# A change to a kernel

A Trainium2 kernel in raw Bass. Each change is traced through the code before it is run; then its result is given, and at the end why.

## The inputs

From the reference program:

~~~python
kernel_name = 'mk_decoder_postln_d1_seqx_r8_1d619e'
~~~

The reference program's inputs, by name, type and shape:

~~~text
x: float32 [4, 256, 128]
ctx_1024: float32 [4, 256, 128]
L0_attn_w_qkv: float32 [128, 384]
L0_attn_b_qkv: float32 [384]
L0_attn_w_out: float32 [128, 128]
L0_attn_b_out: float32 [128]
L0_xattn_Wq: float32 [128, 128]
L0_xattn_bq: float32 [128]
L0_xattn_Wk: float32 [128, 128]
L0_xattn_bk: float32 [128]
L0_xattn_Wv: float32 [128, 128]
L0_xattn_bv: float32 [128]
L0_xattn_Wo: float32 [128, 128]
L0_xattn_bo: float32 [128]
L0_ffn_router_w: float32 [16, 128]
L0_ffn_gate_up_w: float32 [16, 128, 256]
L0_ffn_down_w: float32 [16, 128, 128]
L0_ffn_shared_gate_w: float32 [256, 128]
L0_ffn_shared_up_w: float32 [256, 128]
L0_ffn_shared_down_w: float32 [128, 256]
~~~

## The kernel

This version passes the check below. Parts that the changes do not touch are left out, as marked.

~~~python
from contextlib import ExitStack
import numpy as np
import concourse.bass as bass
from concourse import mybir
F32 = mybir.dt.float32
F32R = mybir.dt.float32r
BF16 = mybir.dt.bfloat16
U32 = mybir.dt.uint32
ALU = mybir.AluOpType
ACT = mybir.ActivationFunctionType
AX = mybir.AxisListType
B, S, D, H, HD = 4, 256, 128, 16, 8
WINDOW = 128
HALF = WINDOW // 2
N_TOK = B * S
P = 128
NT = S // P
E, TOP_K, F = 16, 2, 128
NSH = 2
NE = E + NSH
EPS = 1e-5
SCALE = float(HD) ** -0.5
BAND = P + HALF
MASKED = -1e30
NJ = 2 * B
NPART = 3
KS_ROWS, KT_ROWS = 72, 75
AHEAD = 22
VW = 32
TWO_ONES = 1.0 + 16256.0 / 8388608.0
ONES0, ONES_ROWS = 64, 32
CH = S
CT = CH // P
NC = N_TOK // CH
PT_RING, W_RING = 8, 9
NS = 4
GU_RING = 4
SPLIT0, SPLIT_STEP = 68, 4
POOL_OF_4 = 2
BAND_LAG = 1
W_AHEAD = 8
DOWN_LAG = 6
PART_LAG = 2
LATE_RING = 8
FULL_RING = 6
GU_CH = 2 * 2 * F
MOE0 = NJ * H
EARLY0, EARLY_STEP, EARLY = 105, 1, 23
LAST = MOE0 + NC * NE - EARLY + 14
SPLIT_DOWN0, DOWN_CH = MOE0 - 15, 2
THREE = range(EARLY, NC * NE - 2)
BQ, BK, BV, XQ, XQS, XK, XKS, XV = range(8)
WQ, WQS, WK, WKS, WV, WO = range(6)
def is_local(j):
    return j < B
LOCAL_AT = {"q": -49, "q_hi": -47, "q_mid": -44, "k_stack": -40, "q_stack": -40, "v": -20, "neg_max": -7, "nm_turn": -5, "o_even": 14,
            "o_odd": 18, "norm0": 20, "norm1": 22, "o_turn": 24, "proj": 26, "ln": 27, "y_turn": 29}
CROSS_AT = {"k": -50, "k_hi": -47, "k_mid": -45, "k_stack": -40, "q": -34, "q_hi": -33, "q_mid": -32, "q_stack": -32, "v": -29,
            "neg_max": -7, "nm_turn": -6, "o_even": 13, "o_odd": 18, "norm0": 20, "norm1": 22, "o_turn": 24,
            "proj": 26, "ln": 28, "y_turn": 30, "route": 31, "gates": 33, "w_turn": 35}
BLOCK_AT = {0: {"v": -3}, 1: {"v": -17}, 2: {"q": -55, "q_hi": -53, "q_mid": -50, "k_stack": -45, "q_stack": -45},
            3: {"k_stack": -31, "q_stack": -31}}
LAST_AT = {"o_odd": 16, "norm0": 17, "norm1": 20, "o_turn": 21, "proj": 22, "ln": 25, "y_turn": 26, "route": 28,
           "gates": 36, "w_turn": 41}
MOVED = {("act", "cross", "o_even"): 1, ("act", "cross", "route"): 1, ("act", "last", "o_odd"): 1,
         ("act", "last", "q_hi"): -1, ("dve", "last", "gates"): -1, ("dve", "last", "ln"): -1,
         ("dve", "last", "norm1"): -1}
PV_LAG = 6
WARM = 16
def tasks_at(n, engine="pe"):
    out = []
    for j in range(NJ):
        at = {**(LOCAL_AT if is_local(j) else CROSS_AT), **BLOCK_AT.get(j, {}), **(LAST_AT if j == NJ - 1 else {})}
        kind = "last" if j == NJ - 1 else "local" if is_local(j) else "cross"
        out += [(name, j) for name, d in at.items() if n == H * j + d + MOVED.get((engine, kind, name), 0)]
    return out
STEPS = range(-60, LAST)
A_TASKS = [t for n in STEPS for t in tasks_at(n) if t[0] in ("q", "k", "v", "nm_turn")]
K_ORDER = [j for n in STEPS for name, j in tasks_at(n) if name == ("q" if is_local(j) else "k")]
E_TASKS = [t for n in STEPS for t in tasks_at(n) if t[0] in ("norm0", "norm1", "o_turn", "proj", "y_turn", "route",
                                                             "w_turn")]
def unit_step(m):
    return EARLY0 + EARLY_STEP * m if m < EARLY else MOE0 + m - EARLY
def unit_at(n):
    found = [m for m in range(EARLY) if unit_step(m) == n] if n < MOE0 else [n - MOE0 + EARLY]
    return found[0] if found else None
def weigh_step(g):
    return 4 * g + PV_LAG if g < 4 * NJ - 1 else MOE0
def pool_bands(pair):
    return pair % 4 < POOL_OF_4
def bands_by_pool(pairs):
    return sum(pool_bands(pair) for pair in range(pairs))
TANH_LAST = 127
def expert_order(i):
    return (E + i) if i < NSH else i - NSH
def decoder_layer(nc, t, scratch_parts, scratch_w, out):
    ctx = ExitStack()
    with ctx:
        def sb(name, shape, dt=F32):
            return ctx.enter_context(nc.sbuf_tensor(name, shape, dt))
        def sem(name):
            return ctx.enter_context(nc.semaphore(name))
        def bank(name):
            return ctx.enter_context(nc.psum_tensor(name, [P, 512], F32))
        xT, ctxT = sb("xT", [P, N_TOK]), sb("ctxT", [P, N_TOK])
        x_tok = sb("x_tok", [P, B * NT, D])
        w_attn = sb("w_attn", [P, 4, D])
        w_cross = sb("w_cross", [P, 6, D])
        bias = sb("bias", [P, 8])
        out_bias = sb("out_bias", [P, 2, D])
        cos_t, sin_t = sb("cos_t", [P, S]), sb("sin_t", [P, S])
        ident = sb("ident", [P, P])
        ident_b = sb("ident_b", [P, P], BF16)
        band = sb("band", [P, NT * BAND], BF16)
        iota = sb("iota", [P, E])
        w_router = sb("w_router", [P, E])
        w_gu = sb("w_gu", [P, GU_RING, GU_CH])
        w_gu_hi = sb("w_gu_hi", [P, NE * 2 * F], F32R)
        w_gu_lo = sb("w_gu_lo", [P, NE * 2 * F], F32R)
        w_down = sb("w_down", [P, NE, D])
        half_neg = sb("half_neg", [P, NT])
        full = [sb("q_full", [P, S]), sb("k_full", [P, S])]
        rope = [sb("q_rope", [P, 2, S]), sb("k_rope", [P, 2, S])]
        rest = [sb("q_rest", [P, S]), sb("k_rest", [P, S])]
        parts = [sb("q_parts", [P, NPART, S], BF16), sb("k_parts", [P, NPART, S], BF16)]
        q_stack = [sb(f"q_stack{i}", [P, H, S], BF16) for i in range(NS)]
        k_stack = [sb(f"k_stack{i}", [P, H, S], BF16) for i in range(NS)]
        v_ones = [sb(f"v_ones{i}", [P, NT, H, VW]) for i in range(3)]
        row_max = [sb(f"row_max{i}", [P, NT, H]) for i in range(2)]
        nm_rest = sb("nm_rest", [P, 2, NT, H])
        nm = sb("nm", [P, NT, NPART, H], BF16)
        nm_t = sb("nm_t", [NPART * H, S], BF16)
        probs = sb("probs", [P, PT_RING, NT * S])
        oT = sb("oT", [P, 4, S])
        denom = sb("denom", [P, H])
        o_tok = sb("o_tok", [P, NT, D])
        oT_n = sb("oT_n", [P, S])
        z = sb("z", [P, NT, D])
        stats, mean_var = sb("stats", [P, NT, 6]), sb("mean_var", [P, NT, 2])
        var_eps, rstd = sb("var_eps", [P, NT]), sb("rstd", [P, NT])
        y1 = x_tok
        y1_res = xT[:, :].rearrange("p (n d) -> p n d", d=D)
        y1T = sb("y1T", [P, N_TOK])
        y2 = ctxT[:, :].rearrange("p (n d) -> p n d", d=D)
        y2T = y1T
        y2T_hi, y2T_lo = sb("y2T_hi", [P, N_TOK], F32R), sb("y2T_lo", [P, N_TOK], F32R)
        logits = sb("logits", [P, NT, E])
        top, top_at = sb("top", [P, NT, 8]), sb("top_at", [P, NT, 8], U32)
        top_f = sb("top_f", [P, NT, 8])
        gate_e, gate_s = sb("gate_e", [P, NT, TOP_K]), sb("gate_s", [P, NT, TOP_K])
        pick = sb("pick", [P, NT, E])
        w_full = sb("w_full", [P, NT, E])
        wT = sb("wT", [E, S])
        w_bc = [stack[:, h:h + 2, :].rearrange("p h s -> p (h s)").bitcast(F32)
                for stack, first in ((q_stack[0], 8), (k_stack[0], 4)) for h in range(first, H, 2)]
        downT = w_bc.pop()
        spare = q_stack[0][:, 0:8, :].rearrange("p h s -> p (h s)").bitcast(F32).rearrange("p (a b c) -> p a b c",
                                                                                          a=2, b=2)
        silu, h_raw = spare[:, 0], spare[:, 1]
        h_full = sb("h_full", [P, FULL_RING, CH])
        h_hi, h_lo = [stack[:, :, :].rearrange("p h s -> p (h s)").bitcast(F32R).rearrange("p (r c) -> p r c", c=CH)
                      for stack in (q_stack[3], k_stack[3])]
        routed_down = [stack[:, :, :].rearrange("p h s -> p (h s)").bitcast(F32R).rearrange("p (e d) -> p e d", d=D)
                       for stack in (q_stack[1], k_stack[1])]
        shared_down = [stack[:, 0:2 * NSH, :].rearrange("p h s -> p (h s)").bitcast(F32R).rearrange(
            "p (e d) -> p e d", d=D) for stack in (q_stack[2], k_stack[2])]
        spare = k_stack[0][:, 0:4, :].rearrange("p h s -> p (h s)").bitcast(F32).rearrange("p (a n d) -> p a n d",
                                                                                          a=2, d=D)
        z3, y3 = spare[:, 0], spare[:, 1]
        stats3, mean_var3 = sb("stats3", [P, CT, 6]), sb("mean_var3", [P, CT, 2])
        var_eps3, rstd3 = sb("var_eps3", [P, CT]), sb("rstd3", [P, CT])
        half_neg3 = sb("half_neg3", [P, CT])
        ps_s = [bank("ps_s0"), bank("ps_s1")]
        ps_t = [bank("ps_t0"), bank("ps_t1")]
        ps_o = [bank("ps_o0"), bank("ps_o1")]
        ps_a, ps_e = bank("ps_a"), bank("ps_e")
        ld_first, ld_v, ld_cross, ld_tok = sem("ld_first"), sem("ld_v"), sem("ld_cross"), sem("ld_tok")
        ld_x = sem("ld_x")
        masks_ready = sem("masks_ready")
        ld_gu, ld_route, ld_down = [sem(f"ld_gu{i}") for i in range(GU_RING)], sem("ld_route"), sem("ld_down")
        ones_made, cols_fixed = sem("ones_made"), sem("cols_fixed")
        res_ready = sem("res_ready")
        a_filled, e_filled = sem("a_filled"), sem("e_filled")
        roped = [sem("q_roped"), sem("k_roped")]
        full_ready = [sem("q_full_ready"), sem("k_full_ready")]
        hi_ready = [sem("q_hi"), sem("k_hi")]
        rest_ready = [sem("q_rest_ready"), sem("k_rest_ready")]
        mid_ready = [sem("q_mid_ready"), sem("k_mid_ready")]
        lo_ready = [sem("q_lo"), sem("k_lo")]
        scr_written = [sem("q_scr"), sem("k_scr")]
        stacked = [[sem(f"{x}_stacked{i}") for i in range(NS)] for x in "qk"]
        half_stacked = [sem("q_half_stacked"), sem("k_half_stacked")]
        v_ready = sem("v_ready")
        s_scored, max_ready = sem("s_scored"), sem("max_ready")
        nm_ready, nm_turned = sem("nm_ready"), sem("nm_turned")
        nm_stacked = [sem(f"nm_stacked{i}") for i in range(2)]
        t_scored, exp_done = sem("t_scored"), sem("exp_done")
        banded = sem("banded")
        pv_done, o_out = sem("pv_done"), sem("o_out")
        o_norm, o_turned, z_ready = sem("o_norm"), sem("o_turned"), sem("z_ready")
        var_ready, rstd_ready, y_ready = sem("var_ready"), sem("rstd_ready"), sem("y_ready")
        yT_ready, y2_split = sem("yT_ready"), sem("y2_split")
        y1_res_ready = sem("y1_res_ready")
        logits_ready = sem("logits_ready")
        top_ready, gate_exp, w_ready, wT_ready = sem("top_ready"), sem("gate_exp"), sem("w_ready"), sem("wT_ready")
        w_scr = sem("w_scr")
        w_bc_ready = [sem(f"w_bc_ready{i}") for i in range(W_RING)]
        gu_split = sem("gu_split")
        wd_hi, wd_lo = sem("wd_hi"), sem("wd_lo")
        h_hi_ready, h_lo_ready = sem("h_hi_ready"), sem("h_lo_ready")
        gu_done, silu_done, gu_read = sem("gu_done"), sem("silu_done"), sem("gu_read")
        h_ready, down_done = sem("h_ready"), sem("down_done")
        down_out_T, down_turned = sem("down_out_T"), sem("down_turned")
        var3_ready, rstd3_ready, y3_ready = sem("var3_ready"), sem("rstd3_ready"), sem("y3_ready")
        stored = sem("stored")
        dve_step = sem("dve_step")
        pool_step = sem("pool_step")
        def tok(b):
            return slice(b * S, (b + 1) * S)
        def a_turn(name, j):
            return A_TASKS.index((name, j))
        def e_turn(name, j):
            return E_TASKS.index((name, j))
        def turn_of(side, j):
            return K_ORDER.index(j) if side else j
        def sides_with_q(j):
            return (0, 1) if is_local(j) and j > 1 else (0,)
        def parts_of(side, j):
            if j == 1:
                return probs[:, side, 0:NPART * S // 2].bitcast(BF16).rearrange("p (a s) -> p a s", a=NPART)
            return parts[side]
        def score_of(j, i):
            return i % 8 // 4, 4 * (i // 8) + i % 4
        def q_cols(j, kt):
            return (HALF * kt, BAND) if is_local(j) else (0, S)
        def routed(m):
            return (m // NE) * E + max(0, m % NE - NSH)
        def in_parts(m):
            return m in THREE
        def part_turn(m):
            return m - THREE.start
        def down_part(side, e, count=1):
            part, at = (routed_down, e) if e < E else (shared_down, e - E)
            return part[side][:, at:at + count, :]
        def down_split_at(n):
            k = n - SPLIT_DOWN0
            return k if 0 <= k < NE // DOWN_CH else None
        def full_free(eng, m):
            prev = m - FULL_RING
            if prev >= 0 and in_parts(prev):
                eng.wait_ge(h_lo_ready, part_turn(prev) + 1)
            elif prev >= 0:
                eng.wait_ge(down_done, prev + 1)
        def gu_bank(m):
            return ps_s[m % 2] if m < EARLY else (ps_t + ps_s)[(m - EARLY) % 4]
        def bank_before(m):
            before = [k for k in range(m) if gu_bank(k) is gu_bank(m)]
            return before[-1] if before else None
        def gate_up_of(m):
            return gu_bank(m)[:, 0:CH], gu_bank(m)[:, CH:2 * CH]
        def down_out(c):
            return (ps_a, ps_o[0], ps_o[1], ps_a)[c][:, 0:CT * D]
        def scratch_rows(j, side):
            flat = scratch_parts[j, side].rearrange("a p t -> (a p t)")
            return flat.rearrange("(r n) -> r n", n=H * S)
        def halves(j):
            return (slice(0, H // 2), slice(H // 2, H)) if j == 0 or j >= B else (slice(0, H),)
        def write_q(eng, j):
            eng.wait_ge(lo_ready[0], j + 1)
            eng.wait_ge(mid_ready[0], j + 1)
            dst = scratch_rows(j, 0).rearrange("(a d) (h t) -> a (d h) t", a=NPART, h=H)
            eng.dma_start(dst.rearrange("a p t -> p a t"), parts_of(0, j)[:, :, :]).then_inc(scr_written[0], 16)
        def write_k(eng, j):
            rows = scratch_rows(j, 1).rearrange("(d b) (h t) -> b d h t", b=NPART, h=H)
            for b, ready in enumerate((hi_ready, mid_ready, lo_ready)):
                eng.wait_ge(ready[1], turn_of(1, j) + 1)
                eng.dma_start(rows[b], parts_of(1, j)[:, b, :]).then_inc(scr_written[1], 16)
        def stack_rows(side, j, heads):
            dst = (q_stack, k_stack)[side][j % NS][0:KS_ROWS, heads, :].rearrange("p h t -> p (h t)")
            src = scratch_rows(j, side).rearrange("r (h t) -> r h t", h=H)[:, heads, :].rearrange("r h t -> r (h t)")
            return dst, src
        def stack_sem(side, j, heads):
            return half_stacked[side] if heads.stop < H else stacked[side][j % NS]
        def read_q(eng, j, heads):
            if j >= NS:
                eng.wait_ge(t_scored, H * (j - NS + 1))
            eng.wait_ge(scr_written[0], 16 * (j + 1))
            dst, src = stack_rows(0, j, heads)
            eng.dma_start(dst, src.unsqueeze(1).to_broadcast([NPART * HD, NPART, src.shape[1]])
                          ).then_inc(stack_sem(0, j, heads), 16)
        def read_k(eng, j, heads):
            if j >= NS:
                eng.wait_ge(t_scored, H * (j - NS + 1))
            else:
                eng.wait_ge(ones_made, j + 1)
            eng.wait_ge(scr_written[1], 16 * NPART * (turn_of(1, j) + 1))
            dst, src = stack_rows(1, j, heads)
            rows = NPART * HD
            for a in range(NPART):
                eng.dma_start(dst[rows * a:rows * (a + 1)], src).then_inc(stack_sem(1, j, heads), 16)
        block = ctx.enter_context(nc.Block())
        @block.sync
        def _(sp):
            sp.dma_start(w_attn[:, 0:2], t["w_attn"][:, 0:2]).then_inc(ld_first, 16)
            sp.dma_start(w_attn[:, 2:4], t["w_attn"][:, 2:4]).then_inc(ld_v, 16)
            sp.dma_start(xT[:, S:N_TOK], t["xT"][:, S:N_TOK]).then_inc(ld_x, 16)
            sp.dma_start(x_tok[:], t["x"].rearrange("(n p) d -> p n d", p=P)).then_inc(ld_tok, 16)
            sp.dma_start(out_bias[:], t["out_bias"].partition_broadcast(P)).then_inc(ld_tok, 16)
            for n in STEPS:
                for name, j in tasks_at(n, "sp"):
                    if name == "q_mid" and is_local(j):
                        write_k(sp, j)
                    if name == "q_mid" and j == 1:
                        read_k(sp, 0, halves(0)[1])
                    if name == "q_mid" and j > 1:
                        write_q(sp, j)
                    if name == "k_mid":
                        write_k(sp, j)
                    if name == "k_stack":
                        if j in (2, 3):
                            sp.wait_ge(nm_stacked[j % 2], 16)
                        read_k(sp, j, slice(0, H) if j else halves(0)[0])
                    if name == "q_stack" and j:
                        for heads in halves(j):
                            read_q(sp, j, heads)
                    if name == "q_stack" and j == 2:
                        sp.dma_start(w_cross[:], t["w_cross"]).then_inc(ld_cross, 16)
                        sp.dma_start(ctxT[:], t["ctxT"]).then_inc(ld_cross, 16)
                        sp.dma_start(cos_t[:], t["cos"]).then_inc(ld_cross, 16)
                        sp.dma_start(sin_t[:], t["sin"]).then_inc(ld_cross, 16)
                        sp.dma_start(w_router[:], t["w_router"]).then_inc(ld_route, 16)
                        sp.dma_start(iota[:], t["iota"]).then_inc(ld_route, 16)
                for k in range(NE // 2):
                    if n == SPLIT0 + SPLIT_STEP * (k - GU_RING) + 1:
                        if k >= GU_RING:
                            sp.wait_ge(gu_split, 2 * (k - GU_RING + 1))
                        sp.dma_start(w_gu[:, k % GU_RING, :],
                                     t["w_gu"][:, k * GU_CH:(k + 1) * GU_CH]).then_inc(ld_gu[k % GU_RING], 16)
                        if k == 0:
                            sp.dma_start(w_down[:], t["w_down"]).then_inc(ld_down, 16)
                unit = unit_at(n)
                if unit is not None:
                    for m in (range(W_AHEAD) if unit == 0 else [unit + W_AHEAD - 1]):
                        if m >= NC * NE or m % NE < NSH:
                            continue
                        r = routed(m)
                        c = m // NE
                        sp.wait_ge(w_scr, 16 * (c + 1))
                        if r == 0:
                            sp.wait_ge(t_scored, H * (NJ - 3))
                        if r >= W_RING:
                            prev = r - W_RING
                            sp.wait_ge(h_ready, prev + 1)
                        sp.dma_start(w_bc[r % W_RING],
                                     scratch_w[expert_order(m % NE), c * CH:(c + 1) * CH].partition_broadcast(P)
                                     ).then_inc(w_bc_ready[r % W_RING], 16)
                    for c in range(NC):
                        if unit == NE * (c + 1) + DOWN_LAG + 5:
                            sp.wait_ge(y3_ready, c + 1)
                            sp.dma_start(out[c * CH:(c + 1) * CH, :].rearrange("(n p) d -> p n d", p=P),
                                         y3[:]).then_inc(stored, 16)
            sp.wait_ge(stored, 16 * NC)
        @block.tensor
        def _(pe):
            def first_scores(j, i):
                unit = H * j + i
                qt, pair = score_of(j, i)
                k0, width = q_cols(j, qt)
                dst = ps_s[unit % 2]
                if i == 0 and j == 0:
                    pe.wait_ge(half_stacked[0], 16)
                    pe.wait_ge(half_stacked[1], 16 * NPART)
                if i == 0 and j >= B:
                    pe.wait_ge(half_stacked[0], 16 * (j - B + 2))
                    pe.wait_ge(stacked[1][j % NS], 16 * NPART * (j // NS + 1))
                if i == (0 if 0 < j < B else 8):
                    pe.wait_ge(stacked[0][j % NS], 16 * (j // NS + 1))
                    if j < B:
                        pe.wait_ge(stacked[1][j % NS], 16 * NPART * (j // NS + 1))
                if unit >= 2:
                    pe.wait_ge(max_ready, unit - 1)
                if is_local(j):
                    if unit == 0:
                        pe.wait_ge(masks_ready, 3)
                    pe.matmul(dst[:, 0:2 * width],
                              ident_b[:, :],
                              band[:, qt * BAND:(qt + 1) * BAND].unsqueeze(1).to_broadcast([P, 2, BAND]),
                              start=True, stop=False, skip_group_check=True)
                for k in range(2):
                    h = 2 * pair + k
                    last = pe.matmul(dst[:, k * width:(k + 1) * width],
                                     q_stack[j % NS][0:KS_ROWS, h, qt * P:(qt + 1) * P],
                                     k_stack[j % NS][0:KS_ROWS, h, k0:k0 + width],
                                     start=not is_local(j), stop=True, skip_group_check=True)
                last.then_inc(s_scored, 1)
            def second_scores(j, h):
                unit = H * j + h
                dst = ps_t[unit % 2]
                if h == 0:
                    pe.wait_ge(nm_stacked[j % 2], 16 * (j // 2 + 1))
                if unit >= 2:
                    pe.wait_ge(exp_done, unit - 1)
                width = q_cols(j, 0)[1]
                on_band = is_local(j) and not pool_bands(unit // 2)
                if on_band:
                    pe.matmul(dst[:, 0:NT * width], ident_b[:, :], band[:, :], start=True, stop=False,
                              skip_group_check=True)
                for kt in range(NT):
                    q0 = q_cols(j, kt)[0]
                    last = pe.matmul(dst[:, kt * width:(kt + 1) * width],
                                     k_stack[j % NS][0:KT_ROWS, h, kt * P:(kt + 1) * P],
                                     q_stack[j % NS][0:KT_ROWS, h, q0:q0 + width],
                                     start=not on_band, stop=True, skip_group_check=True)
                last.then_inc(t_scored, 1)
            def weigh_values(j, g):
                pe.wait_ge(exp_done, H * j + 4 * g + 4)
                if is_local(j) and bands_by_pool(2 * (4 * j + g) + 2):
                    pe.wait_ge(banded, bands_by_pool(2 * (4 * j + g) + 2))
                if g == 0:
                    pe.wait_ge(v_ready, j + 1)
                if g % 2 == 0 and j >= 1:
                    pe.wait_ge(o_out, 2 * (j - 1) + g // 2 + 1)
                for kt in range(NT):
                    q0, width = q_cols(j, kt)
                    for c in range(4):
                        h = 4 * g + c
                        col = (g % 2) * S + q0
                        last = pe.matmul(ps_o[g // 2][32 * c:32 * c + VW, col:col + width],
                                         v_ones[j % 3][:, kt, h, :],
                                         probs[:, (H * j + h) % PT_RING, kt * width:(kt + 1) * width],
                                         start=(kt == 0), stop=(kt == NT - 1), skip_group_check=True)
                last.then_inc(pv_done, 1)
            def turn_a(name, j):
                k = a_turn(name, j)
                if k:
                    last, i = A_TASKS[k - 1]
                    if last == "q" and is_local(i):
                        pe.wait_ge(full_ready[0], i + 1)
                        pe.wait_ge(full_ready[1], turn_of(1, i) + 1)
                    elif last == "q":
                        pe.wait_ge(roped[0], i - B + 1)
                    elif last == "k":
                        pe.wait_ge(roped[1], i - B + 1)
                    elif last == "v":
                        pe.wait_ge(v_ready, i + 1)
                    else:
                        pe.wait_ge(nm_turned, i + 1)
            def turn_e(name, j):
                k = e_turn(name, j)
                if k:
                    last, i = E_TASKS[k - 1]
                    if last in ("norm0", "norm1"):
                        pe.wait_ge(o_norm, 2 * i + int(last[-1]) + 1)
                    elif last == "o_turn":
                        pe.wait_ge(o_turned, i + 1)
                    elif last == "proj":
                        pe.wait_ge(z_ready, i + 1)
                    elif last == "y_turn" and is_local(i):
                        pe.wait_ge(yT_ready, i + 1)
                    elif last == "y_turn":
                        pe.wait_ge(y2_split, i - B + 1)
                    elif last == "route":
                        pe.wait_ge(logits_ready, i - B + 1)
                    else:
                        pe.wait_ge(wT_ready, i - B + 1)
            def task(name, j):
                b = j % B
                if name in ("q", "k"):
                    turn_a(name, j)
                    if is_local(j):
                        if j == 0:
                            pe.wait_ge(ld_first, 48)
                        if j == 1:
                            pe.wait_ge(ld_x, 16)
                        pairs = [(w_attn[:, 0, :], xT), (w_attn[:, 1, :], xT)]
                    elif name == "q":
                        pe.wait_ge(yT_ready, b + 1)
                        pairs = [(w_cross[:, WQ, :], y1T), (w_cross[:, WQS, :], y1T)]
                    else:
                        pe.wait_ge(ld_cross, 64)
                        pairs = [(w_cross[:, WK, :], ctxT), (w_cross[:, WKS, :], ctxT)]
                    for k, (w, src) in enumerate(pairs):
                        dst = ps_o[j][:, 0:S] if k and j < 2 else ps_a[:, k * S:(k + 1) * S]
                        last = pe.matmul(dst, w, src[:, tok(b)], start=True, stop=True)
                    last.then_inc(a_filled, 1)
                elif name == "v":
                    turn_a(name, j)
                    if j == 0:
                        pe.wait_ge(ld_v, 16)
                    src, w = (xT, w_attn[:, 2, :]) if is_local(j) else (ctxT, w_cross[:, WV, :])
                    for kt in range(NT):
                        at = b * S + kt * P
                        last = pe.matmul(ps_a[:, kt * D:(kt + 1) * D], src[:, at:at + P], w, start=True, stop=True)
                    last.then_inc(a_filled, 1)
                elif name == "nm_turn":
                    turn_a(name, j)
                    pe.wait_ge(nm_ready, j + 1)
                    for qt in range(NT):
                        last = pe.transpose(ps_a[0:NPART * H, :].bitcast(BF16)[:, qt * P:(qt + 1) * P],
                                            nm[:, qt].rearrange("p a h -> p (a h)"), ident_b[:, :])
                    last.then_inc(a_filled, 1)
                elif name in ("norm0", "norm1"):
                    turn_e(name, j)
                    qt = int(name[-1])
                    pe.wait_ge(o_out, 2 * j + 2)
                    for g in range(4):
                        last = pe.transpose(ps_e[:, g * P:(g + 1) * P], oT[:, g, qt * P:(qt + 1) * P], ident[:, :])
                    last.then_inc(e_filled, 1)
                elif name == "o_turn":
                    turn_e(name, j)
                    for qt in range(NT):
                        last = pe.transpose(ps_e[:, qt * P:(qt + 1) * P], o_tok[:, qt, :], ident[:, :])
                    last.then_inc(e_filled, 1)
                elif name == "proj":
                    turn_e(name, j)
                    w = w_attn[:, 3, :] if is_local(j) else w_cross[:, WO, :]
                    for qt in range(NT):
                        last = pe.matmul(ps_e[:, qt * D:(qt + 1) * D], oT_n[:, qt * P:(qt + 1) * P], w,
                                         start=True, stop=True)
                    last.then_inc(e_filled, 1)
                elif name == "y_turn":
                    turn_e(name, j)
                    pe.wait_ge(y_ready, j + 1)
                    y = y1 if is_local(j) else y2
                    for qt in range(NT):
                        last = pe.transpose(ps_e[:, qt * P:(qt + 1) * P], y[:, b * NT + qt, :], ident[:, :])
                    last.then_inc(e_filled, 1)
                elif name == "route":
                    turn_e(name, j)
                    pe.wait_ge(yT_ready, j + 1)
                    if j == B:
                        pe.wait_ge(ld_route, 32)
                    for qt in range(NT):
                        at = b * S + qt * P
                        last = pe.matmul(ps_e[:, qt * E:(qt + 1) * E], y2T[:, at:at + P], w_router[:, :],
                                         start=True, stop=True)
                    last.then_inc(e_filled, 1)
                elif name == "w_turn":
                    turn_e(name, j)
                    pe.wait_ge(w_ready, b + 1)
                    for qt in range(NT):
                        last = pe.transpose(ps_e[0:E, qt * P:(qt + 1) * P], w_full[:, qt, :], ident[:, :])
                    last.then_inc(e_filled, 1)
            def gate_up(m):
                c, e = m // NE, expert_order(m % NE)
                if m == 0:
                    pe.wait_ge(gu_split, 2 * NE // 2)
                    pe.wait_ge(max_ready, NJ * H)
                if m == EARLY:
                    pe.wait_ge(exp_done, NJ * H)
                if m % NE == 0:
                    pe.wait_ge(y2_split, c + 1)
                if bank_before(m) is not None:
                    pe.wait_ge(gu_read, bank_before(m) + 1)
                for k, dst in enumerate(gate_up_of(m)):
                    col = (2 * e + k) * F
                    for i, (w, y) in enumerate(((w_gu_hi, y2T_hi), (w_gu_hi, y2T_lo), (w_gu_lo, y2T_hi))):
                        last = pe.matmul(dst, w[:, col:col + F], y[:, c * CH:(c + 1) * CH],
                                         start=(i == 0), stop=(i == 2), skip_group_check=True)
                last.then_inc(gu_done, 1)
            def down(m):
                c, e = m // NE, expert_order(m % NE)
                if in_parts(m):
                    pe.wait_ge(h_lo_ready, part_turn(m) + 1)
                elif e < E:
                    pe.wait_ge(h_ready, routed(m) + 1)
                else:
                    pe.wait_ge(gu_read, m + 1)
                if m == THREE.start:
                    pe.wait_ge(wd_lo, NE // DOWN_CH)
                if m == 0:
                    pe.wait_ge(ld_down, 16)
                    pe.wait_ge(nm_turned, NJ)
                if m in (NE, 2 * NE):
                    pe.wait_ge(o_out, 2 * NJ - 2 + m // NE)
                if m == 3 * NE:
                    pe.wait_ge(var3_ready, 1)
                if in_parts(m):
                    hi, lo = h_hi[:, m % LATE_RING, :], h_lo[:, m % LATE_RING, :]
                    products = [(down_part(0, e)[:, 0, :], hi), (down_part(1, e)[:, 0, :], hi),
# ... lines 581 to 587 left out
            def turn_down(c):
                pe.wait_ge(down_out_T, c + 1)
                for k in range(CT):
                    last = pe.transpose(down_out(c)[:, k * P:(k + 1) * P], downT[:, k * P:(k + 1) * P], ident[:, :])
                last.then_inc(down_turned, 1)
            def keep_warm(products):
                pe.wait_ge(masks_ready, 3)
                for _ in range(products):
                    pe.matmul(ps_t[0][:, 0:NT * BAND], ident_b[:, :], band[:, :], start=True, stop=True,
                              skip_group_check=True)
# ... lines 598 to 620 left out
        def _(dve):
            chain = [0]
            def link(ins):
                chain[0] += 1
                ins.then_inc(dve_step, 1)
                dve.wait_ge(dve_step, chain[0])
            def rows_of_ones(i):
                dve.memset(k_stack[i][ONES0:ONES0 + ONES_ROWS].rearrange("p h s -> p (h s)").bitcast(F32),
                           TWO_ONES).then_inc(ones_made, 1)
            rows_of_ones(0)
            rows_of_ones(1)
            for j in range(2):
# ... lines 633 to 644 left out
                dve.tensor_tensor(part[:, 2, :], rest[1][:, :], part[:, 1, :],
                                  ALU.subtract).then_inc(lo_ready[1], 1)
            for i in range(2, NS):
                rows_of_ones(i)
            def maxima(j, i):
                unit = H * j + i
                qt, pair = score_of(j, i)
                width = q_cols(j, 0)[1]
                dve.wait_ge(s_scored, unit + 1)
                if i == 0 and j >= 2:
                    dve.wait_ge(nm_ready, j - 1)
                dve.tensor_reduce(row_max[j % 2][:, qt, 2 * pair:2 * pair + 2],
                                  ps_s[unit % 2][:, 0:2 * width].rearrange("p (k w) -> p k w", k=2),
                                  AX.X, ALU.max).then_inc(max_ready, 1)
# ... lines 659 to 672 left out
            def layer_norm_stats(src, st, mv, ve, tiles, ready):
                for k in range(tiles):
                    last = dve.bn_stats(st[:, k, :], src[:, k, :])
                link(last)
                for k in range(tiles):
                    last = dve.bn_aggr(mv[:, k, :], st[:, k, :])
                link(last)
                dve.tensor_scalar(ve[:, :], mv[:, :, 1], EPS, None, ALU.add).then_inc(ready, 1)
            def task(name, j):
# ... lines 682 to 686 left out
                if name == "neg_max":
                    dve.wait_ge(max_ready, H * (j + 1))
                    if j >= 1:
                        dve.wait_ge(a_filled, a_turn("nm_turn", j - 1) + 1)
                    m = row_max[j % 2]
                    link(dve.tensor_scalar(nm[:, :, 0, :], m[:, :, :], -1.0, None, ALU.mult))
# ... lines 693 to 774 left out
            def hidden_lo(m):
                if in_parts(m):
                    dve.wait_ge(h_hi_ready, part_turn(m) + 1)
                    dve.tensor_tensor(h_lo[:, m % LATE_RING, :], h_full[:, m % FULL_RING, :],
                                      h_hi[:, m % LATE_RING, :].bitcast(F32), ALU.subtract).then_inc(h_lo_ready, 1)
            def down_lo(k):
                e = k * DOWN_CH
                dve.wait_ge(wd_hi, k + 1)
                dve.tensor_tensor(down_part(1, e, DOWN_CH), w_down[:, e:e + DOWN_CH, :],
                                  down_part(0, e, DOWN_CH).bitcast(F32), ALU.subtract).then_inc(wd_lo, 1)
            def last_norm_stats(c):
                dve.wait_ge(down_turned, c + 1)
                if c:
                    dve.wait_ge(y3_ready, c)
                link(dve.tensor_tensor(z3[:, :, :].rearrange("p n d -> p (n d)"), down_out(c),
                                       y2[:, CT * c:CT * (c + 1), :].rearrange("p n d -> p (n d)"), ALU.add))
                layer_norm_stats(z3, stats3, mean_var3, var_eps3, CT, var3_ready)
            def last_norm(c):
                dve.wait_ge(rstd3_ready, c + 1)
                if c:
                    dve.wait_ge(stored, 16 * c)
                for k in range(CT):
                    last = dve.tensor_scalar(y3[:, k, :], z3[:, k, :], mean_var3[:, k, 0:1], rstd3[:, k:k + 1],
                                             ALU.subtract, ALU.mult)
                last.then_inc(y3_ready, 1)
# ... lines 800 to 817 left out
        def _(act):
            act.dma_start(xT[:, tok(0)], t["xT"][:, tok(0)]).then_inc(ld_first, 16)
            act.dma_start(bias[:], t["bias"]).then_inc(ld_first, 16)
            def exponentials(j, h):
                unit = H * j + h
                width = NT * q_cols(j, 0)[1]
                act.wait_ge(t_scored, unit + 1)
                if unit >= PT_RING:
                    act.wait_ge(pv_done, (unit - PT_RING) // 4 + 1)
                act.activation(probs[:, unit % PT_RING, 0:width], ps_t[unit % 2][:, 0:width], ACT.Exp,
                               scale=SCALE).then_inc(exp_done, 1)
            def hi_part(side, j):
                k = turn_of(side, j)
                act.wait_ge(full_ready[side], k + 1)
                if k > 1:
                    act.wait_ge(scr_written[side], (16, 16 * NPART)[side] * k)
                act.activation(parts_of(side, j)[:, 0, :], full[side][:, :], ACT.Copy).then_inc(hi_ready[side], 1)
            def mid_part(side, j):
                act.wait_ge(rest_ready[side], turn_of(side, j) + 1)
                act.activation(parts_of(side, j)[:, 1, :], rest[side][:, :], ACT.Copy).then_inc(mid_ready[side], 1)
            def task(name, j):
                b = j % B
                if name == "q" and is_local(j):
                    act.wait_ge(a_filled, a_turn(name, j) + 1)
                    for side in sides_with_q(j):
# ... lines 843 to 846 left out
                        ins.then_inc(full_ready[side], 1)
                if name == "q_hi":
                    for side in sides_with_q(j):
                        hi_part(side, j)
                if name == "k_hi":
                    hi_part(1, j)
                if name == "q_mid":
                    for side in sides_with_q(j):
                        mid_part(side, j)
                    if j == 0:
                        write_q(act, 0)
                    if j == 1:
                        read_q(act, 0, halves(0)[0])
                        write_q(act, 1)
                        read_q(act, 0, halves(0)[1])
                if name == "k_mid":
                    mid_part(1, j)
                if name == "v":
# ... lines 865 to 869 left out
                    act.activation(v_ones[j % 3][:, :, :, 0:HD],
                                   ps_a[:, 0:NT * D].rearrange("p (n h c) -> p n h c", n=NT, c=HD),
                                   ACT.Copy).then_inc(v_ready, 1)
                if name == "nm_turn":
                    act.wait_ge(a_filled, a_turn(name, j) + 1)
                    if j:
                        act.wait_ge(nm_stacked[(j - 1) % 2], 16 * ((j - 1) // 2 + 1))
                    act.activation(nm_t[:, :], ps_a[0:NPART * H, :].bitcast(BF16)[:, 0:S],
                                   ACT.Copy).then_inc(nm_turned, 1)
                    act.wait_ge(nm_turned, j + 1)
                    if j >= NS:
                        act.wait_ge(t_scored, H * (j - NS + 1))
                    act.dma_start(q_stack[j % NS][KS_ROWS:KT_ROWS, :, :], nm_t[:, :]).then_inc(nm_stacked[j % 2], 16)
                if name in ("o_even", "o_odd"):
                    k = int(name == "o_odd")
# ... lines 885 to 911 left out
            def gate(m):
                act.wait_ge(gu_done, m + 1)
                if m == 0:
                    act.wait_ge(t_scored, H * (NJ - 3))
                if m >= 2:
                    act.wait_ge(gu_read, m - 1)
                if unit_step(m) > TANH_LAST:
                    act.activation(silu[:, m % 2, :], gate_up_of(m)[0], ACT.Silu).then_inc(silu_done, 1)
                else:
                    act.activation(silu[:, m % 2, :], gate_up_of(m)[0], ACT.Tanh, scale=0.5).then_inc(silu_done, 1)
            def hidden_hi(m):
                if in_parts(m):
                    if expert_order(m % NE) < E:
                        act.wait_ge(h_ready, routed(m) + 1)
                    else:
                        act.wait_ge(gu_read, m + 1)
                    if part_turn(m) >= LATE_RING:
                        act.wait_ge(down_done, m - LATE_RING + 1)
                    act.activation(h_hi[:, m % LATE_RING, :], h_full[:, m % FULL_RING, :],
                                   ACT.Copy).then_inc(h_hi_ready, 1)
            def down_hi(k):
                e = k * DOWN_CH
                if k == 0:
                    act.wait_ge(ld_down, 16)
                    act.wait_ge(t_scored, H * (NJ - 2))
                if e == E:
                    act.wait_ge(t_scored, H * (NJ - 1))
                act.activation(down_part(0, e, DOWN_CH), w_down[:, e:e + DOWN_CH, :], ACT.Copy).then_inc(wd_hi, 1)
# ... lines 940 to 958 left out
        def _(pool):
# ... lines 960 to 978 left out
            def fix_columns(i):
                pool.memset(v_ones[i][:, :, :, HD + 1:VW], 0.0)
                pool.memset(v_ones[i][:, :, :, HD:HD + 1], 1.0).then_inc(cols_fixed, 1)
            def split(side, j):
                k = turn_of(side, j)
                pool.wait_ge(hi_ready[side], k + 1)
                if k:
                    pool.wait_ge(lo_ready[side], k)
                    pool.wait_ge(mid_ready[side], k)
                pool.tensor_tensor(rest[side][:, :], full[side][:, :], parts_of(side, j)[:, 0, :],
                                   ALU.subtract).then_inc(rest_ready[side], 1)
            def lo_part(side, j):
                pool.wait_ge(mid_ready[side], turn_of(side, j) + 1)
                pool.wait_ge(rest_ready[side], turn_of(side, j) + 1)
                pool.tensor_tensor(parts_of(side, j)[:, 2, :], rest[side][:, :], parts_of(side, j)[:, 1, :],
                                   ALU.subtract).then_inc(lo_ready[side], 1)
            def sum_rope(side, j):
                pool.wait_ge(roped[side], j - B + 1)
                pool.wait_ge(rest_ready[side], turn_of(side, j))
                pool.tensor_tensor(full[side][:, :], rope[side][:, 0, :], rope[side][:, 1, :],
                                   ALU.add).then_inc(full_ready[side], 1)
            def task(name, j):
# ... lines 1001 to 1003 left out
                if name == "k":
                    sum_rope(1, j)
                if name == "q_hi":
                    for side in sides_with_q(j):
                        split(side, j)
                if name == "k_hi":
                    split(1, j)
                if name == "q_mid":
                    for side in sides_with_q(j):
                        lo_part(side, j)
# ... lines 1014 to 1025 left out
            def split_weights(k):
                cols = slice(k * GU_CH, (k + 1) * GU_CH)
                pool.wait_ge(ld_gu[k % GU_RING], 16 * (k // GU_RING + 1))
                pool.tensor_scalar(w_gu_hi[:, cols], w_gu[:, k % GU_RING, :], 1.0, 0.0, ALU.mult,
                                   ALU.add).then_inc(gu_split, 1)
                pool.wait_ge(gu_split, 2 * k + 1)
                pool.tensor_tensor(w_gu_lo[:, cols], w_gu[:, k % GU_RING, :], w_gu_hi[:, cols].bitcast(F32),
                                   ALU.subtract).then_inc(gu_split, 1)
            def keep_band(pair):
                if not pool_bands(pair):
                    return
                pool.wait_ge(exp_done, 2 * pair + 2)
                at = 2 * pair % PT_RING
                for first, width, base, sign in ((0, HALF, HALF, 1), (HALF, P, 0, -1), (BAND, P, 0, 1),
                                                 (BAND + P, HALF, 0, -1)):
                    cols = probs[:, at:at + 2, first:first + width]
                    last = pool.affine_select(out=cols, in_=cols, compare_op=ALU.is_ge, fill=0.0, base=base,
                                              pattern=[[0, 2], [sign, width]], channel_multiplier=-sign)
                last.then_inc(banded, 1)
            def gated(m):
                if expert_order(m % NE) < E:
                    r = routed(m)
                    pool.wait_ge(gu_read, m + 1)
                    pool.wait_ge(w_bc_ready[r % W_RING], 16 * (r // W_RING + 1))
                    full_free(pool, m)
                    pool.tensor_tensor(h_full[:, m % FULL_RING, :], h_raw[:, m % 2, :], w_bc[r % W_RING],
                                       ALU.mult).then_inc(h_ready, 1)
# ... lines 1053 to 1080 left out
    def by_dim(w):
        return w.reshape(w.shape[:-1] + (H, HD)).swapaxes(-1, -2).reshape(w.shape)
    def swap_halves(w):
        s = w.shape
        return by_dim(w.reshape(s[:-1] + (H, 2, HD // 2))[..., ::-1, :].reshape(s))
# ... lines 1086 to 1106 left out
def _tables():
    inv_freq = (1.0 / 10000.0 ** (np.arange(0, HD, 2, dtype=np.float32) / np.float32(HD))).astype(np.float32)
    angle = np.arange(S, dtype=np.float32)[None, :] * inv_freq[:, None]
    cos, sin = np.cos(angle).astype(np.float32), np.sin(angle).astype(np.float32)
    return {
        "cos": np.repeat(np.concatenate([cos, cos]), H, axis=0),
        "sin": np.repeat(np.concatenate([-sin, sin]), H, axis=0),
        "iota": np.tile(np.arange(E, dtype=np.float32), (P, 1)),
    }
def kernel(**inputs):
# ... lines 1117 to 1121 left out
    t = {n: nc.dram_tensor(n + "_dram", a.shape, _mybir.dt.from_np(a.dtype), kind="ExternalInput").ap()
         for n, a in arrays.items()}
    scratch_parts = nc.dram_tensor("scratch_parts", [NJ, 2, NPART, P, S], _mybir.dt.bfloat16).ap()
    scratch_w = nc.dram_tensor("scratch_w", [E, N_TOK], _mybir.dt.float32).ap()
    out = nc.dram_tensor("out_dram", [N_TOK, D], _mybir.dt.float32, kind="ExternalOutput").ap()
# ... lines 1127 to 1130 left out
~~~

## The check

Each version is built for the chip and then run in the instruction-level simulator with its race detector on. The run must end, and the outputs must be finite and agree with the reference within bounds. A version can fail by a data race, a semaphore race, a deadlock, NaN or inf, wrong values, a read of memory that it has not written, or a refusal by the build. The simulator fills memory that was never written with NaN and refuses most reads of bytes that still belong to an earlier tile.

## Change 1, to the kernel above

~~~diff
--- before.py
+++ after.py
@@ -58,8 +58,8 @@
 CROSS_AT = {"k": -50, "k_hi": -47, "k_mid": -45, "k_stack": -40, "q": -34, "q_hi": -33, "q_mid": -32, "q_stack": -32, "v": -29,
             "neg_max": -7, "nm_turn": -6, "o_even": 13, "o_odd": 18, "norm0": 20, "norm1": 22, "o_turn": 24,
             "proj": 26, "ln": 28, "y_turn": 30, "route": 31, "gates": 33, "w_turn": 35}
-BLOCK_AT = {0: {"v": -3}, 1: {"v": -17}, 2: {"q": -55, "q_hi": -53, "q_mid": -50, "k_stack": -45, "q_stack": -45},
-            3: {"k_stack": -31, "q_stack": -31}}
+BLOCK_AT = {0: {"v": 1, "nm_turn": -7}, 1: {"v": -13}, 2: {"q": -55, "q_hi": -53, "q_mid": -50, "k_stack": -45, "q_stack": -45},
+            3: {"q": -45, "q_hi": -43, "q_mid": -40, "k_stack": -31, "q_stack": -31}}
 LAST_AT = {"o_odd": 16, "norm0": 17, "norm1": 20, "o_turn": 21, "proj": 22, "ln": 25, "y_turn": 26, "route": 28,
            "gates": 36, "w_turn": 41}
 MOVED = {("act", "cross", "o_even"): 1, ("act", "cross", "route"): 1, ("act", "last", "o_odd"): 1,
@@ -264,7 +264,7 @@
             flat = scratch_parts[j, side].rearrange("a p t -> (a p t)")
             return flat.rearrange("(r n) -> r n", n=H * S)
         def halves(j):
-            return (slice(0, H // 2), slice(H // 2, H)) if j == 0 or j >= B else (slice(0, H),)
+            return (slice(0, H // 2), slice(H // 2, H)) if j < 2 or j >= B else (slice(0, H),)
         def write_q(eng, j):
             eng.wait_ge(lo_ready[0], j + 1)
             eng.wait_ge(mid_ready[0], j + 1)
@@ -319,9 +319,11 @@
                     if name == "k_stack":
                         if j in (2, 3):
                             sp.wait_ge(nm_stacked[j % 2], 16)
-                        read_k(sp, j, slice(0, H) if j else halves(0)[0])
+                        read_k(sp, j, halves(j)[0] if j < 2 else slice(0, H))
                     if name == "q_stack" and j:
                         for heads in halves(j):
+                            if j == 1 and heads.stop == H:
+                                read_k(sp, 1, heads)
                             read_q(sp, j, heads)
                     if name == "q_stack" and j == 2:
                         sp.dma_start(w_cross[:], t["w_cross"]).then_inc(ld_cross, 16)
@@ -367,13 +369,13 @@
                 qt, pair = score_of(j, i)
                 k0, width = q_cols(j, qt)
                 dst = ps_s[unit % 2]
-                if i == 0 and j == 0:
-                    pe.wait_ge(half_stacked[0], 16)
-                    pe.wait_ge(half_stacked[1], 16 * NPART)
+                if i == 0 and j < 2:
+                    pe.wait_ge(half_stacked[0], 16 * (j + 1))
+                    pe.wait_ge(half_stacked[1], 16 * NPART * (j + 1))
                 if i == 0 and j >= B:
-                    pe.wait_ge(half_stacked[0], 16 * (j - B + 2))
+                    pe.wait_ge(half_stacked[0], 16 * (j - B + 3))
                     pe.wait_ge(stacked[1][j % NS], 16 * NPART * (j // NS + 1))
-                if i == (0 if 0 < j < B else 8):
+                if i == (0 if 1 < j < B else 8):
                     pe.wait_ge(stacked[0][j % NS], 16 * (j // NS + 1))
                     if j < B:
                         pe.wait_ge(stacked[1][j % NS], 16 * NPART * (j // NS + 1))
~~~

### Trace

**Step 1. The hunks.**
- `BLOCK_AT`: block 0 gets v at step 1 (was -3) and nm_turn at -7 (was -5). Block 1 gets v at 3 (was -1). Block 3 gets q at 3, q_hi at 5 and q_mid at 8 (were -1, 1, 4). It touches `ps_a`, `A_TASKS`, `full`, `parts`, `scr_written`, `nm_t`.
- `halves`: block 1 is now split in two, heads 0-7 and 8-15. Through `stack_sem` its first half moves to `half_stacked`.
- SP, `k_stack`: block 1 reads only its first half of K.
- SP, `q_stack`: the second half of K for block 1 is read before its second half of Q.
- `first_scores`: i == 0 waits 16*(j+1) and 48*(j+1) on `half_stacked` for j < 2. Cross blocks wait 16*(j-B+3). The `stacked` wait moves to i == 8 for j = 1.

**Step 2. Order on `ps_a`.** `A_TASKS` now begins q0 (-49), q1 (-33), q2 (-23), nm0 (-7), v0 (1), v1 (3), q3 (3), nm1 (11), v2 (12), k4 (14). At step 3 both engines use `tasks_at`, which lists j = 1 before j = 3, so PE and ACT agree. `turn_a("nm_turn", 0)` follows q2 and waits `full_ready` >= 3, met by ACT at step -23. `turn_a("q", 3)` follows v1 and waits `v_ready` >= 2. v0 is first used at `weigh_step(0)` = 6, after step 1. v1 is first used at g = 4, step 22. The moved v tasks come early enough.

**Step 3. Can nm_turn(0) at -7 hang?** DVE's neg_max(0) is also at -7 and waits `max_ready` >= 16. With `AHEAD = 22`, unit 15 would be scored at step -7 as well. If PE runs its tasks before `first_scores` inside one step, PE waits for its own later matmul. The PE loop (lines 598 to 620) is left out, so this cannot be settled. DVE must already place maxima before neg_max if it uses the same offset, which makes the harmless order the likelier one. This stays a possibility only.

**Step 4. Block 3 moved later.** q_mid(3) on SP is at 8, where `write_k` and `write_q` run. Its stack reads are at 48-31 = 17, later on SP. The wait `nm_stacked[1]` >= 16 there is fed by nm_turn(1) at 11 on ACT. `K_ORDER` stays 0, 1, 2, 3, 4, since k(4) is at 14. `sum_rope(1, 4)` waits `rest_ready[1]` >= 4, which split(1, 3) at step 5 supplies. That closes these moves.

**Step 5. Do the counts of the split agree?** `half_stacked[0]` gets 16 from block 0, 16 from block 1, then 16 per cross block. Block 4 waits 16*(4-4+3) = 48, and block 7 waits 96 = 16 + 16 + 4*16. `half_stacked[1]` gets 48 from block 0 and 48 from block 1; block 1 waits 96. `stacked[0][1]` gets 16 from block 1's second half and `stacked[1][1]` gets 48. At i = 8 the waits are 16 and 48. Block 5 then waits 32 and 96, which match. `score_of(1, i)` for i < 8 gives pairs 0..3, so heads 0..7, the half that was waited for. All final totals are right.

**Step 6. Is the order of reads on SP sound?** k_stack(1) and q_stack(1) are both at 16-40 = -24. In dict order k_stack comes first: K heads 0-7 (3 DMAs), Q heads 0-7, K heads 8-15, Q heads 8-15. `read_k` waits `ones_made` >= 2 and `scr_written[1]` >= 96. `read_q` waits `scr_written[0]` >= 32. Every head is loaded once. No bytes are missing.

**Step 7. Who can meet PE's wait for block 0?** PE at unit 0 waits `half_stacked[0]` >= 16 and `half_stacked[1]` >= 48. The intended increments are ACT's `read_q(act, 0, halves(0)[0])` at q_mid(1), step 16-44 = -28, and SP's `read_k(sp, 0, ...)` at step -40. The new ones are SP's reads of block 1 at step -24, on the same two semaphores. Does any wait hold SP at step -24 until block 0's reads have landed, or until PE has passed unit 0?

- `read_q(sp, 1, ...)` waits `scr_written[0]` >= 32, meaning write_q(0) and write_q(1) landed. On ACT, write_q(1) is issued after `read_q(act, 0, first)`, but nothing waits for that read. The Trainium skill, "DMA: Bandwidth & Descriptors", states that DMAs are not ordered by queue or engine, and that two in-flight DMAs sharing one semaphore can fill each other's count. So to the detector write_q(1) landed likely does not prove the block 0 read's own increment on `half_stacked[0]`.
- `if j >= NS: eng.wait_ge(t_scored, ...)` does not apply to j = 1.
- SP's waits before step -24 are hi, mid and lo ready for blocks 0 and 1, `ones_made` and `scr_written`. None comes from PE's unit 0 or from `half_stacked`.
- `nm_stacked[j % 2]` is waited on only for j in (2, 3), from step 32-45 = -13 onward, too late.

So 16 increments on `half_stacked[0]` are likely, to the detector, any mix of the block 0 and block 1 reads. Likewise the 48 on `half_stacked[1]` can mix six DMAs. The wait on `half_stacked[1]` at unit 0 can be satisfied by the wrong transfers, and PE could then read `k_stack[0]` before it is filled.

**Step 8. Was this already so for the other users?** Before, block 1 used `stacked[side][1]` alone. The next user of `half_stacked[0]` was block 4, whose `read_q` waits `t_scored` >= 16, after PE passed unit 0. Block 5's first read needs `scr_written[0]` >= 96, hence q(5) on PE at step 46, after `first_scores(4, 0)` near 42. Those uses are ordered by data. Block 1's use is the only one with no such link. For block 1's own wait of 32 and 96, block 4's read is behind `t_scored` >= 16 and q(4) on PE at step 30, well after unit 16, so that one holds.

**Step 9. `probs` as part storage for block 1.** The exponentials write `probs` slots 0 and 1 that held block 1's parts. ACT's `hi_part(side, 2)` waits `scr_written` 32 and 96 at step -21, before exp(0). This closes.

**Step 10. Weighing.** Counts, coverage and `ps_a` order hold. The possible hang of step 3 rests on unseen lines and is less likely. The mixing of block 0 and block 1 increments on `half_stacked` exists on every schedule as an unordered pair, starting at the very first score unit. It is met first. In timing the block 0 reads would usually land first, so wrong values are improbable, but the race detector should report the semaphore. The forecast is a semaphore race.

Verdict before the run: it fails with a semaphore race (chance of passing: 10 in 100).

### Result

The version failed with a semaphore race.

~~~text
SemaphoreRace: SP (I-81) increments semaphore 140:k_half_stacked from 48 to 64 and is not ordered after PE (I-454)'s wait for it >= 48, which can be met by SP (I-65) (incremented it to 16), SP (I-66) (incremented it to 32), SP (I-67) (incremented it to 48) and also by SP (I-66) (incremented it to 32), SP (I-67) (incremented it to 48) and this update: on hardware the wait may pass after either.
~~~

## Trying a fix

Step 7 found this: I-65 to I-67 are block 0's three K reads, I-81 is block 1's first, and I-454 is PE's wait for 48 at unit 0. Separate semaphores for block 1's first halves repair it, Q's unordered 16 included.

~~~diff
--- before.py
+++ after.py
@@ -191,4 +191,5 @@
         stacked = [[sem(f"{x}_stacked{i}") for i in range(NS)] for x in "qk"]
         half_stacked = [sem("q_half_stacked"), sem("k_half_stacked")]
+        first_stacked = [sem("q_first_stacked"), sem("k_first_stacked")]
         v_ready = sem("v_ready")
         s_scored, max_ready = sem("s_scored"), sem("max_ready")
@@ -281,5 +282,7 @@
             return dst, src
         def stack_sem(side, j, heads):
-            return half_stacked[side] if heads.stop < H else stacked[side][j % NS]
+            if heads.stop < H:
+                return (first_stacked if j == 1 else half_stacked)[side]
+            return stacked[side][j % NS]
         def read_q(eng, j, heads):
             if j >= NS:
@@ -371,8 +374,9 @@
                 dst = ps_s[unit % 2]
                 if i == 0 and j < 2:
-                    pe.wait_ge(half_stacked[0], 16 * (j + 1))
-                    pe.wait_ge(half_stacked[1], 16 * NPART * (j + 1))
+                    half = first_stacked if j else half_stacked
+                    pe.wait_ge(half[0], 16)
+                    pe.wait_ge(half[1], 16 * NPART)
                 if i == 0 and j >= B:
-                    pe.wait_ge(half_stacked[0], 16 * (j - B + 3))
+                    pe.wait_ge(half_stacked[0], 16 * (j - B + 2))
                     pe.wait_ge(stacked[1][j % NS], 16 * NPART * (j // NS + 1))
                 if i == (0 if 1 < j < B else 8):
~~~

Block 1's first halves now reach 16 and 48 on semaphores nobody else raises, so unit 0's counts hold only block 0's reads. Cross blocks return to 32 through 80 on `half_stacked[0]`, ordered as in step 8. Two more semaphores fit. The remaining risk is a second fault hidden by the first: `nm_turn` of block 0 at -7, in the step that scores unit 15, rests on the left-out PE loop. Chance of passing: 82 in 100.

The patched version passed the check.

The pass confirms that separate semaphores for block 1's first halves remove the race, and that the new `BLOCK_AT` places, among them `nm_turn` of block 0 at -7, do not hang in the simulator; the patched version was not run on a chip. It cures the fault and adds no wait between the blocks' reads. It gives up two semaphores and no part of the change. The Q side was mended unnamed by the message, so no run tested that part alone.

## Why change 1 failed

For a wait for at least a count, an increment it did not count is safe when ordered after the wait or after the increments it counted. Issue order gives neither, by the Trainium skill's "DMA: Bandwidth & Descriptors". Before the change, block 1 signalled `stacked[side][1]`, and only block 0's K reads raised `half_stacked[1]`. On a chip PE could read stack rows that have not landed. That harm is real by the skill page, though not run.

The trace in hindsight. Step 7 decided it, by asking whether any wait holds SP's reads of block 1 until PE has passed unit 0. It also found the Q-side twin, which the message does not name and which is likely. Step 3 left a hang open on the unseen PE loop. The patched version keeps the same `BLOCK_AT` and passes, so that doubt is closed in the simulator. The moves of steps 2 and 4 pass there too.

To carry over. When a change routes another block's DMAs onto an existing semaphore, check that some wait holds their issue until the earlier consumer's wait has passed, or until the increments it counts have landed. Correct totals do not show this, and issue order on the queue does not supply it.
